# A change to a kernel

A Trainium2 kernel in Tile. Each change is traced through the code before it is run; then its result is given, and at the end why.

## The inputs

From the reference program:

~~~python
kernel_name = 'mk_perceiver_d2_seqx_r4_5b85a5'
~~~

The reference program's inputs, by name, type and shape:

~~~text
x: float32 [64, 64, 256]
ctx_1024: float32 [64, 256, 256]
mask_BxS2_ik0: int32 [64, 256]
L0_xattn_Wq: float32 [256, 256]
L0_xattn_bq: float32 [256]
L0_xattn_Wk: float32 [256, 256]
L0_xattn_bk: float32 [256]
L0_xattn_Wv: float32 [256, 256]
L0_xattn_bv: float32 [256]
L0_xattn_Wo: float32 [256, 256]
L0_xattn_bo: float32 [256]
L0_attn_context: float32 [2, 512, 192]
L0_attn_Wq: float32 [256, 1024]
L0_attn_Wk: float32 [192, 1024]
L0_attn_Wv: float32 [192, 1024]
L0_attn_Wout: float32 [1024, 256]
L0_attn_bout: float32 [256]
L0_ffn_ew: float32 [6, 3]
L0_ffn_act_w: float32 [6]
L0_ffn_We: float32 [20, 256, 256]
L0_ffn_be: float32 [20, 256]
L0_ffn_Wq: float32 [6, 256, 256]
L0_ffn_Wk: float32 [6, 256, 256]
L0_ffn_Wv: float32 [6, 256, 256]
L0_ffn_Wo: float32 [6, 256, 256]
L0_ffn_ln_g: float32 [256]
L0_ffn_ln_b: float32 [256]
L1_attn_A: float32 [16]
L1_attn_W_b: float32 [16, 256]
L1_attn_b_b: float32 [16]
L1_attn_W_c: float32 [256, 16]
L1_attn_b_c: float32 [256]
L1_attn_D: float32 [256]
L1_attn_W_t: float32 [1, 256]
L1_attn_b_t: float32 [1]
L1_attn_W_o: float32 [256, 256]
L1_attn_b_o: float32 [256]
L1_ffn_W_fc: float32 [1024, 256]
L1_ffn_b_fc: float32 [1024]
L1_ffn_A_fc: float32 [16, 256]
L1_ffn_B_fc: float32 [1024, 16]
L1_ffn_W_proj: float32 [256, 1024]
L1_ffn_b_proj: float32 [256]
L1_ffn_A_proj: float32 [16, 1024]
L1_ffn_B_proj: float32 [256, 16]
~~~

## The kernel

This version passes the check below. Parts that the changes do not touch are left out, as marked.

~~~python
import math
from contextlib import ExitStack
import concourse.bass as bass
import concourse.tile as tile
from concourse import mybir
from concourse.masks import make_identity
from concourse._compat import with_exitstack
class Event:
    def __init__(self):
        self.t = None
class Res:
    def __init__(self, n):
        self.free = [0.0] * n
class Thread:
    def __init__(self, gen, prio):
        self.gen, self.prio, self.ready, self.src, self.req, self.done = gen, prio, 0.0, None, None, Event()
class Sched:
    ENGINES = ("PE", "ACT", "DVE", "POOL", "Q")
    OF = {"PE": "PE", "ACT": "ACT", "DVE": "DVE", "POOL": "POOL", "Q": "Q", "A": "ACT"}
# ... lines 20 to 22 left out
        self.dma = self.dge = 0.0
# ... lines 24 to 34 left out
    def spawn(self, gen, prio=None):
        th = Thread(gen, self.n if prio is None else prio)
        self.n += 1
        if self.cur is not None:
            th.ready, th.src = self.cur.ready, self.cur.src
        self.threads.append(th)
        self._step(th)
        return th
    def curprio(self):
        return self.cur.prio
    def rel(self, r):
        r.free.append(self.cur.ready)
    def delay(self, ns):
        self.cur.ready += ns
    def set(self, ev):
        ev.t = self.cur.ready
    def _step(self, th, val=None):
        prev, self.cur = self.cur, th
        try:
            th.req = th.gen.send(val)
        except StopIteration:
            th.req = None
            th.done.t = th.ready
            self.threads.remove(th)
        self.cur = prev
    def _grant(self):
        moved = True
        while moved:
            moved = False
            for th in sorted(self.threads, key=lambda t: t.prio):
                r = th.req
                if isinstance(r, Thread):
                    r = r.done
# ... lines 68 to 71 left out
                elif isinstance(r, Event):
# ... lines 73 to 77 left out
                if t > th.ready:
                    th.ready, th.src = t, "DVE"
                self._step(th)
                moved = True
    def run(self):
        while True:
# ... lines 84 to 87 left out
            for th in self.threads:
                r = th.req
# ... lines 90 to 93 left out
                for o in r:
                    t = th.ready + self.lat(th.src, o[0])
# ... lines 96 to 100 left out
                    key = (t, th.prio, t + o[1])
                    if best is None or key < best[0]:
                        best = (key, th, o)
            if best is None:
                raise RuntimeError("deadlock: " + str([(t.prio, t.gen.__name__, t.req) for t in self.threads]))
            (s, _, _), th, o = best
            if isinstance(th.req, list):
                start = lambda o: max(th.ready + self.lat(th.src, o[0]), self.eng[self.OF[o[0]]])
                o = min(th.req, key=lambda o: start(o) + o[1])
# ... lines 110 to 113 left out
            if e in "QA":
# ... lines 115 to 118 left out
                th.ready, th.src = (self.dma + 930 if x else t + 640), None
            else:
                self.eng[e] = s + c
                th.ready, th.src = s + c, e
            self.busy[self.OF[e]] += c if e != "A" else 200
            self.log.append((s, c, e, th.gen.__name__, th.prio))
            self._step(th, e)
F32 = mybir.dt.float32
F32R = mybir.dt.float32r
BF16 = mybir.dt.bfloat16
F16 = mybir.dt.float16
I32 = mybir.dt.int32
AF = mybir.ActivationFunctionType
ALU = mybir.AluOpType
AX = mybir.AxisListType
PSUM = bass.MemoryType.PSUM
LN_EPS = 1e-5
PSCALE = 14.0 * math.log(2.0)
def PE(n, cols=512):
# ... lines 138 to 143 stand in the diff
    return "DVE", 1.042 * n + 66 + 61 * ap
def DVEF(n):
    return "DVE", 0.521 * n + 68
def POOL(n):
    return "POOL", 2.1 * n + 40
def Q(kb=64, wait=True):
    return "Q", 640.0, kb * 2.84, wait
def QT(kb):
    return "Q", 350.0 + kb * 3.5, kb * 3.5, True
class Ctx:
    def __init__(self, tc, es):
        self.tc, self.nc = tc, tc.nc
        self.s = Sched()
        nc = self.nc
        cp = es.enter_context(tc.tile_pool(name="const", bufs=1))
        self.ident = cp.tile([128, 128], F32, name="ident")
        make_identity(nc, self.ident)
# ... lines 161 to 164 left out
    def dma(self, out, in_, eng=None):
        if out.dtype == F32R:
            out = f(out)
        if in_.dtype == F32R:
            in_ = f(in_)
        (eng or self.nc.sync).dma_start(out, in_)
# ... lines 171 to 173 left out
class Buf:
    def __init__(self, k, es, name, bufs, shape, dtype=F32, space=None):
        kw = {"space": space} if space else {}
        self.pool = es.enter_context(k.tc.tile_pool(name=name, bufs=bufs, **kw))
        self.name, self.shape, self.dtype, self.res, self.k = name, shape, dtype, Res(bufs), k
    def get(self):
        yield self.res
        return self.pool.tile(self.shape, self.dtype, name=self.name)
    def on(self, op):
        yield op[0], op[1], self.res
        return self.pool.tile(self.shape, self.dtype, name=self.name)
    def rel(self):
        self.k.s.rel(self.res)
def f(ap):
    return ap.bitcast(F32)
def split_sb(k, hi, lo, src, n):
# ... lines 190 to 192 left out
    k.nc.vector.tensor_tensor(lo, src, f(hi), ALU.subtract)
def split_any(k, hi, lo, src, n):
    if (yield [DVEF(n), ACT(n)]) == "ACT":
        k.nc.scalar.copy(hi, src)
    else:
        k.nc.vector.tensor_copy(hi, src)
    w = yield [DVE(n), POOL(n)]
    (k.nc.vector if w == "DVE" else k.nc.gpsimd).tensor_tensor(lo, src, f(hi), ALU.subtract)
def split_ps(k, hi, lo, ps, n, bias=None, scale=None):
    nc = k.nc
    ap = bias is not None or scale is not None
    hf = f(hi) if hi.dtype == F32R else hi
    yield ACT(n, ap)
    if bias is not None:
        nc.scalar.activation(hi, ps, AF.Identity, bias=bias)
    elif scale is not None:
        nc.scalar.activation(hi, ps, AF.Copy, scale=scale)
    else:
        nc.scalar.copy(hi, ps)
    yield DVE(n, ap)
    if bias is not None:
        nc.vector.scalar_tensor_tensor(lo, ps, bias, hf, ALU.add, ALU.subtract)
    elif scale is not None:
        nc.vector.scalar_tensor_tensor(lo, ps, scale, hf, ALU.mult, ALU.subtract)
    else:
        nc.vector.tensor_tensor(lo, ps, hf, ALU.subtract)
def mm3(k, out, lhs, rhs, start=True, stop=True):
    n = len(lhs)
    for i, ((ah, al), (bh, bl)) in enumerate(zip(lhs, rhs)):
        k.nc.tensor.matmul(out, ah, bh, start=start and i == 0, stop=False)
        k.nc.tensor.matmul(out, ah, bl, start=False, stop=False)
        k.nc.tensor.matmul(out, al, bh, start=False, stop=stop and i == n - 1)
def layernorm(k, pool, xn, x, n):
# ... lines 226 to 233 left out
    yield "POOL", 800
    nc.gpsimd.tensor_scalar(rs, mv[:, :, 1], LN_EPS, None, ALU.add)
    nc.gpsimd.tensor_tensor(rs, rs, k.mhalf[:, :n], ALU.pow)
    for t in range(n):
        yield "DVE", 323
        nc.vector.tensor_scalar(xn[:, t], x[:, t], mv[:, t, 0:1], rs[:, t:t + 1], ALU.subtract, ALU.mult)
def transpose_split(k, b1, hi, lo, src, n):
    for c in range(2):
        ps = (yield from b1.on(PE(n, 128)))[:, :n * 128]
        for t in range(n):
            k.nc.tensor.transpose(ps[:, t * 128:(t + 1) * 128], src[:, t, c * 128:(c + 1) * 128], k.ident)
        yield from split_ps(k, hi[:, c], lo[:, c], ps, n * 128)
        b1.rel()
def load_wT(k, wp, tp, b1, name, w, n_out, n_in, perm=None):
# ... lines 248 to 260 left out
    for c in range(ni):
        for o0 in range(0, no, 4):
            m = min(4, no - o0)
            ps = yield from b1.on(PE(m, 128))
            for o in range(o0, o0 + m):
                nc.tensor.transpose(ps[:, (o - o0) * 128:(o - o0 + 1) * 128], nat[:, o, c * 128:(c + 1) * 128], k.ident)
            cs = slice(o0 * 128, (o0 + m) * 128)
            yield from split_ps(k, hi[:, c, cs], lo[:, c, cs], ps[:, :m * 128], m * 128)
# ... lines 269 to 285 left out
def load_hl(k, tp, hi, lo, dram, n, scale=None):
# ... lines 287 to 290 left out
    if scale is not None:
        yield DVEF(n)
        k.nc.vector.tensor_scalar(t, t, scale, None, ALU.mult)
    sh = lambda a: a if len(a.shape) == 2 else a.rearrange("p c d -> p (c d)")
    yield from split_sb(k, sh(hi), sh(lo), t, n)
class Ring:
    def __init__(self, tiles):
        self.tiles, self.res = list(tiles), Res(len(tiles))
    def get(self):
        yield self.res
        return self.tiles.pop(0)
    def rel(self, k, t):
        self.tiles.append(t)
        k.s.rel(self.res)
P1 = dict(NB=2,NK=2,xg=2,xn=2,xh=2,qh=1,cn=2,ch=3,kh=1,vr=2,e=5,mx=2,pT=6,o=3,oh=2,xo=3,b1=8,t=4)
def stage1(k, x_in, x_out, ctx, mask, wq, bq, wk, bk, wv, bv, wo, bo, nu=32):
    nc, tc, s = k.nc, k.tc, k.s
    es = ExitStack()
    with es:
        pool = lambda name, bufs, **kw: es.enter_context(tc.tile_pool(name=name, bufs=bufs, **kw))
        wp = pool("s1w", 1)
        b1 = Buf(k, es, "b1", P1["b1"], [128, 512], F32, PSUM)
# ... lines 313 to 373 left out
        with tc.tile_pool(name="s1t", bufs=P1["t"]) as tp:
# ... lines 375 to 399 left out
        vrp = Buf(k, es, "vr", P1["vr"], [128, 2, 8, 32])
        ep = Buf(k, es, "e", P1["e"], [128, 2, 2, 128])
        ptp = Buf(k, es, "pT", P1["pT"], [128, 2, 2, 2, 128], F16)
# ... lines 403 to 406 left out
        sp = pool("s1s", 6)
        psc = wp.tile([128, 1], F32, name="psc")
# ... lines 409 to 414 left out
        left = {}
        def qgroup(g):
# ... lines 417 to 428 left out
            for m in range(2):
                ps = (yield from b1.on(PE(7, 256)))[:, :256]
                ms = slice(m * 128, m * 128 + 128)
                nc.tensor.matmul(ps, W["bq"][:, ms], k.ones[:, :256], start=True, stop=False)
                mm3(k, ps, [(wh[:, c, ms], wl[:, c, ms]) for c in range(2)], [(xh[:, c], xl[:, c]) for c in range(2)], start=False)
                pv = ps.rearrange("p (u b s) -> p u b s", u=2, b=2)
# ... lines 435 to 457 left out
        def values(u, chl):
# ... lines 459 to 463 left out
            for t2 in range(2):
# ... lines 465 to 469 left out
                pv = ps.rearrange("p (t a d) -> p t a d", t=2, d=32)
# ... lines 471 to 483 left out
        def unit(u):
# ... lines 485 to 496 left out
            for m in range(2):
                ps = yield from b1.on(PE(6))
                ms = slice(m * 128, m * 128 + 128)
# ... lines 500 to 519 left out
        def maxima(u, b, j2, mx):
            qs, ks = qst[u % NB], kst[u % NK]
            sc = (yield from b1.on(PE(2, 256))).rearrange("p (j s) -> p j s", j=2)
# ... lines 523 to 527 left out
        def chain(u, b, j2, pt):
            qs, ks = qst[u % NB], kst[u % NK]
            sc = (yield from b1.on(PE(4, 128))).rearrange("p (j c s) -> p j c s", j=2, c=2)
# ... lines 531 to 547 left out
        def half(u, b, h, o):
            vv = vvs[u % NV]
            pts, ths = [], []
# ... lines 551 to 558 left out
            for j in range(4):
                if j == 0:
                    av = (yield from b1.on(op())).rearrange("p (j d) -> p j d", j=4)
# ... lines 562 to 578 left out
        def attend(u):
            yield qready[u]
            yield kready[u]
            mx = sp.tile([128, 16], F32, name="mx")
            ths = [s.spawn(maxima(u, b, j2, mx), prio=s.curprio()) for b in range(2) for j2 in range(4)]
# ... lines 584 to 599 left out
            os, ths = [], []
# ... lines 601 to 641 left out
def stage2(k, x_in, x_out, context, wq, wk, wv, wout, bout, ng=8):
    nc, tc, s = k.nc, k.tc, k.s
    es = ExitStack()
    with es:
        pool = lambda name, bufs, **kw: es.enter_context(tc.tile_pool(name=name, bufs=bufs, **kw))
        wp = pool("s2w", 1)
# ... lines 648 to 654 left out
        with ExitStack() as es2:
            b1 = Buf(k, es2, "b1", 8, [128, 512], F32, PSUM)
            t1 = es2.enter_context(tc.tile_pool(name="s2t1", bufs=1))
            wlp = Buf(k, es2, "wld", 2, [128, 1024])
            cn = t1.tile([128, 8, 192], F32, name="cn")
            cT = t1.tile([128, 2, 2, 1024], F32R, name="cT")
# ... lines 661 to 665 left out
            def ctx_():
# ... lines 667 to 675 left out
                for t2 in range(2):
                    for c, m in parts:
# ... lines 678 to 680 left out
                        cs = slice(512 * t2, 512 * t2 + 512)
                        yield from split_ps(k, cT[:m, 0, c, cs], cT[:m, 1, c, cs], ps[:m], 512)
                        b1.rel()
            def weight(i, nm, w):
                t = wld[nm] = t1.tile([128, 2, 1024], F32, name="w" + nm)
                hl = whl[nm] = wqs if nm == "q" else t1.tile([128, 2, 2, 1024], F32R, name="hl" + nm)
# ... lines 687 to 740 left out
            def project(hi, lo, lhs, rhs, ths, scale):
                for t in ths:
                    yield t
                ps = yield from b1.on(PE(6))
                mm3(k, ps, [cl(*lhs[:1], c, lhs[1]) for c in range(2)], [cl(*rhs[:1], c, rhs[1]) for c in range(2)])
                yield from split_ps(k, hi, lo, ps, 512, scale=scale)
                b1.rel()
            def prep():
# ... lines 749 to 754 left out
                for h in range(8):
                    for n in range(2):
                        ns = slice(512 * n, 512 * n + 512)
                        s.spawn(project(kT[:, h, 0, ns], kT[:, h, 1, ns], (whl["k"], slice(h * 128, h * 128 + 128)),
                                        (cT, ns), (tc_, tw["k"], ts), ksc))
                for t in range(8):
                    for n in range(2):
                        ns = slice(512 * n, 512 * n + 512)
                        s.spawn(project(vv[:, t, 0, ns], vv[:, t, 1, ns], (cT, slice(t * 128, t * 128 + 128)),
                                        (whl["v"], ns), (tc_, tw["v"], ts), vsc))
            evm = [Event() for _ in range(4)]
            s.spawn(prep())
            s.run()
        b1 = Buf(k, es, "b1", 1, [128, 512], F32, PSUM)
        scp = Buf(k, es, "sc", 2, [128, 1024], F32, PSUM)
        avp = Buf(k, es, "av", 1, [128, 512], F32, PSUM)
        acp = Buf(k, es, "acc", 1, [128, 4, 256], F32, PSUM)
        xnp = Buf(k, es, "xn", P2["xn"], [128, 4, 256])
        xhp = Buf(k, es, "xhl", P2["xh"], [128, 2, 2, 512], F32R)
        qp = Buf(k, es, "q", P2["q"], [128, 2, 512], F16)
        ep = Buf(k, es, "e", P2["e"], [128, 1024])
        pp = Buf(k, es, "p", P2["p"], [128, 2, 1024], F16)
        ptp = Buf(k, es, "pT", P2["pT"], [128, 2, 8, 256], F16)
        otp = Buf(k, es, "ot", P2["ot"], [128, 2, 512], F32R)
        xop = Buf(k, es, "xo", P2["xo"], [128, 4, 256])
        sp = pool("s2s", 6)
        xready = [Event() for _ in range(ng)]
        accs, xs, xos = {}, {}, {}
        def norm(g):
# ... lines 784 to 786 left out
            yield from layernorm(k, sp, xn, xn, 4)
# ... lines 788 to 790 left out
            s.set(xready[g])
        def tile_(g, h, qt, q, pT):
            sc = yield from scp.on(PE(6))
            qs = slice(128 * qt, 128 * qt + 128)
            for n in range(2):
                ns = slice(512 * n, 512 * n + 512)
                mm3(k, sc[:, ns], [(q[:, 0, qs], q[:, 1, qs])], [(kT[:, h, 0, ns], kT[:, h, 1, ns])])
            mx = sp.tile([128, 1], F32, name="mx")
            yield DVE(1024)
            nc.vector.tensor_reduce(mx, sc, AX.X, ALU.max, negate=True)
            yield "POOL", 262
            nc.gpsimd.tensor_scalar(mx, mx, esc, None, ALU.mult)
            e = yield from ep.get()
            rs = sp.tile([128, 1], F32, name="rs")
            yield "ACT", 1184
            nc.scalar.activation(e, sc, AF.Exp, bias=mx, scale=esc, accum_out=rs)
            scp.rel()
            yield "DVE", 271
            nc.vector.tensor_scalar(rs, rs, 2.0 ** -14, None, ALU.mult)
            nc.vector.reciprocal(rs, rs)
            p = yield from pp.get()
            yield ACT(1024, 1)
            nc.scalar.activation(p[:, 0], e, AF.Copy, scale=rs)
            yield DVE(1024, 1)
            nc.vector.scalar_tensor_tensor(p[:, 1], e, rs, p[:, 0], ALU.mult, ALU.subtract)
            ep.rel()
            yield QT(512)
            ps = slice(128 * (qt % 2), 128 * (qt % 2) + 128)
            nc.sync.dma_start_transpose(pT.rearrange("p l c q -> p (l c) q")[:, :, ps], p.rearrange("p l s -> p (l s)"))
            pp.rel()
        def head(g, h, prev):
# ... lines 822 to 825 left out
            hs = slice(128 * h, 128 * h + 128)
            mm3(k, ps, [(wqs[:, 0, c, hs], wqs[:, 1, c, hs]) for c in range(2)], [(xhl[:, 0, c], xhl[:, 1, c]) for c in range(2)])
            if h == 7:
                xhp.rel()
            yield from split_ps(k, q[:, 0], q[:, 1], ps, 512, scale=qsc)
            b1.rel()
            yield from attend(g, h, q, prev)
        def attend(g, h, q, prev):
            if h == 7:
                res = s.spawn(residual(g))
            pts, ths = [], []
            for q2 in range(2):
                pT = yield from ptp.get()
                pts.append(pT)
                ths.append([s.spawn(tile_(g, h, 2 * q2 + i, q, pT), prio=s.curprio() + 0.1 * q2) for i in range(2)])
            av = None
            for q2 in range(2):
                for t in ths[q2]:
# ... lines 844 to 846 left out
                if av is None:
                    av = yield from avp.get()
                pT = pts[q2]
                out = av[:, 256 * q2:256 * q2 + 256]
                n = 0
                for a, b in ((0, 0), (0, 1), (1, 0)):
                    for c in range(8):
                        if c % 4 == 0:
                            yield PE16(4, 256)
                        nc.tensor.matmul(out, vv[:, c, b, 128 * h:128 * h + 128], pT[:, a, c], start=n == 0, stop=n == 23)
                        n += 1
                ptp.rel()
            ot = yield from otp.get()
            yield from split_ps(k, ot[:, 0], ot[:, 1], av, 512, scale=vinv)
# ... lines 861 to 869 left out
            for t in range(4):
                ts = slice(128 * t, 128 * t + 128)
                yield PE(3, 256)
                mm3(k, acc[:, t], [(ot[:, 0, ts], ot[:, 1, ts])], [(wos[:, 0, h], wos[:, 1, h])], start=False, stop=h == 7 and t % 2 == 1)
            otp.rel()
            if h == 7:
# ... lines 876 to 878 left out
                nc.vector.tensor_tensor(xo, xo, acc, ALU.add)
# ... lines 880 to 886 left out
            k.dma(xo, x_in[g * 512:(g + 1) * 512].rearrange("(t p) d -> p t d", p=128))
        def main():
            prev = None
            for g in range(ng):
                s.spawn(norm(g), prio=100 * g)
                for h in range(8):
                    prev = s.spawn(head(g, h, prev), prio=100 * g + 10 * h + 1)
            return
            yield
        s.spawn(main())
        s.run()
NODES = 6
EDGES = []
_l = 0
for _c in range(NODES):
    _n = min(_c + 1, 5)
# ... lines 903 to 927 stand in the diff
            nc.sync.dma_start(gb[:, 0], ln_g.unsqueeze(0).to_broadcast([128, 256]))
            nc.sync.dma_start(gb[:, 1], ln_b.unsqueeze(0).to_broadcast([128, 256]))
            bcol = t1.tile([128, 20, 2], F32, name="bcol")
            for c in range(2):
                nc.sync.dma_start(bcol[:, :, c], be[:, 128 * c:128 * c + 128].rearrange("e p -> p e"))
            flat = lambda a: a.rearrange("p c d -> p (c d)")
            def nat(tp, w, n):
                t = tp.tile([128, 2, 256], F32, name="nat" + n)
                yield Q(256)
                k.dma(t, w.rearrange("(c p) d -> p c d", p=128))
                return t
            def col(w, v, out, scale=None, add=None):
                ps = yield from b1.on(("PE", 500))
                for m in range(2):
                    for c in range(2):
                        nc.tensor.matmul(ps[:, 2 * m:2 * m + 1], w[:, c, 128 * m:128 * m + 128], v[:, c:c + 1], start=c == 0, stop=c == 1)
                yield DVE(2)
                pv = ps[:, 0:4].rearrange("p (a b) -> p a b", b=2)[:, :, 0]
                if scale is None:
                    nc.vector.tensor_copy(out, pv)
                elif add is None:
                    nc.vector.tensor_scalar(out, pv, scale, None, ALU.mult)
                else:
                    nc.vector.scalar_tensor_tensor(out, pv, scale, add, ALU.mult, ALU.add)
                b1.rel()
            def prep(c, tp):
                eq, ek, ev = EDGES[c][:3]
                e0, e1, e2, ac = sc[:, 3 * c:3 * c + 1], sc[:, 3 * c + 1:3 * c + 2], sc[:, 3 * c + 2:3 * c + 3], sc[:, 18 + c:19 + c]
                def put(j, ps=None, sb=None, scale=None):
                    o = tp.tile([128, 2, 512], F32R, name="put")
                    if ps is not None:
                        yield from split_ps(k, o[:, 0], o[:, 1], ps, 512, scale=scale)
                        b1.rel()
                    else:
                        t = flat(sb)
                        yield DVEF(512)
                        nc.vector.tensor_scalar(t, t, scale, None, ALU.mult)
# ... lines 965 to 967 left out
                def fold(j, e, w, scale):
# ... lines 969 to 974 left out
                    for m in range(2):
                        for i in range(2):
                            nc.tensor.transpose(ps[:, 256 * m + 128 * i:256 * m + 128 * i + 128], we[:, i, 128 * m:128 * m + 128], k.ident)
                    yield from split_ps(k, flat(eh[:, 0]), flat(eh[:, 1]), ps, 512)
                    b1.rel()
                    for i in range(2):
# ... lines 981 to 984 left out
                        mm3(k, ps[:, 256 * i:256 * i + 256], [(eh[:, 0, m, 128 * i:128 * i + 128], eh[:, 1, m, 128 * i:128 * i + 128]) for m in range(2)],
                            [(xh[:, 0, m], xh[:, 1, m]) for m in range(2)])
                    yield from put(j, ps=ps, scale=scale)
                    return wx, we
                wx, we = yield from fold(1, eq, Wq[c], e0)
                yield from col(wx, bcol[:, eq], bias[:, c, 1], scale=e0)
                yield from put(0, sb=we, scale=e0)
                wx, _ = yield from fold(2, ek, Wk[c], e1)
                yield from col(wx, bcol[:, ek], bias[:, c, 2], scale=e1)
                wx, _ = yield from fold(3, ev, Wv[c], e2)
                bv = tp.tile([128, 2], F32, name="bv")
                yield from col(wx, bcol[:, ev], bv, scale=e2)
# ... lines 997 to 1000 left out
                if c < NODES - 1:
                    yield from col(wo, bv, bias[:, c, 0], scale=ac, add=bq)
                else:
                    ps = yield from b1.on(("PE", 2000))
                    for m in range(2):
                        nc.tensor.matmul(ps[:1, :256], bv[:, m:m + 1], wo[:, m], start=m == 0, stop=m == 1)
                    ber = tp.tile([1, 256], F32, name="ber")
                    yield Q(1)
                    k.dma(ber, be[eq:eq + 1])
                    yield DVE(512)
                    nc.vector.tensor_scalar(ber, ber, e0[:1], None, ALU.mult)
                    nc.vector.scalar_tensor_tensor(ber, ps[:1, :256], ac[:1], ber, ALU.mult, ALU.add)
                    b1.rel()
                    R["row"] = yield from row_hl(k, wp, tp, "brow", ber, 256)
                yield from put(4, sb=wo, scale=ac)
# ... lines 1016 to 1040 stand in the diff
        yp = Buf(k, es, "y", 1, [128, 256])
        sp = pool("s3s", 6)
        flight = Res(P3["S"])
        waves, n = [], 0
        while n < ng:
            m = P3["S"]
            m = min(m, ng - n)
            waves.append(list(range(n, n + m)))
            n += m
        wave_of = {g: w for w, gs in enumerate(waves) for g in gs}
        Wt, Wev, Wleft = {}, {}, {}
        for w, gs in enumerate(waves):
            for c in range(NODES):
                for j in range(5):
                    Wev[w, c, j] = Event()
                    Wleft[w, c, j] = len(gs)
        def weights():
            for w in range(len(waves)):
                for c in range(NODES):
                    for j in (2, 3, 1, 0, 4):
                        t = yield from wb.get()
                        s.delay(2000)
                        yield Q(512)
                        k.dma(t, wdr[c, :, j].rearrange("p l (c d) -> p l c d", c=2))
                        Wt[w, c, j] = t
                        s.set(Wev[w, c, j])
        def wget(g, c, j):
            w = wave_of[g]
            yield Wev[w, c, j]
            return Wt[w, c, j]
        def wdone(g, c, j):
            w = wave_of[g]
            Wleft[w, c, j] -= 1
            if Wleft[w, c, j] == 0:
                wb.rel()
        hl = lambda t, c, cs=slice(None): (t[:, 0, c, cs], t[:, 1, c, cs])
        def sub(g):
            P0 = 10000 * wave_of[g] + 10 * (g - waves[wave_of[g]][0])
            nodes, ready = {}, {c: Event() for c in range(-1, NODES)}
            uses = {c: 0 for c in range(-1, NODES)}
            for c in range(NODES):
                uses[EDGES[c][3]] += 3
                uses[EDGES[c][4]] += 1
# ... lines 1084 to 1119 stand in the diff
                yield started[c]
                yield ready[n]
# ... lines 1122 to 1242 stand in the diff
            yield flight
            t0 = g * 256
            x = yield from xp.get()
            yield Q(256)
            k.dma(x, x_in[t0:t0 + 256].rearrange("(t p) d -> p t d", p=128))
            yield from layernorm(k, sp, x, x, 2)
            nodes[-1] = yield from npool.get()
            yield from transpose_split(k, b1, nodes[-1][:, 0], nodes[-1][:, 1], x, 2)
            xp.rel()
            s.set(ready[-1])
# ... lines 1253 to 1272 stand in the diff
                if c < NODES - 1:
                    nodes[c] = yield from npool.get()
                    for m in range(2):
                        ps = (yield from b1.on(PE(12, 256)))[:, 0:256]
                        ms = slice(128 * m, 128 * m + 128)
                        mm3(k, ps, [hl(w0, q, ms) for q in range(2)] + [hl(w4, q, ms) for q in range(2)],
                            [hl(nodes[n], q) for q in range(2)] + [hl(cT, q) for q in range(2)])
                        yield from split_ps(k, nodes[c][:, 0, m], nodes[c][:, 1, m], ps, 256, bias=bias[:, c, 0, m:m + 1])
                        b1.rel()
                    used(n)
                    ctp.rel()
                    s.set(ready[c])
                else:
                    for p in range(2):
                        ts = slice(128 * p, 128 * p + 128)
                        if p == 0:
# ... lines 1289 to 1293 left out
                        mm3(k, out, [hl(nodes[n], q, ts) for q in range(2)] + [hl(cT, q, ts) for q in range(2)],
                            [hl(w0, q) for q in range(2)] + [hl(w4, q) for q in range(2)], start=False)
                    used(n)
                    ctp.rel()
                wdone(g, c, 0)
                wdone(g, c, 4)
            for p in range(2):
                out = ps[:, 256 * p:256 * p + 256]
                st = sp.tile([128, 6], F32, name="st")
                mv = sp.tile([128, 2], F32, name="mv")
                rs = sp.tile([128, 1], F32, name="rs")
# ... lines 1305 to 1307 left out
                yield "POOL", 900
                nc.gpsimd.tensor_scalar(rs, mv[:, 1:2], 1e-6, None, ALU.add)
# ... lines 1310 to 1315 left out
                nc.vector.tensor_scalar(y, out, mv[:, 0:1], rs, ALU.subtract, ALU.mult)
                yield POOL(256)
                nc.gpsimd.tensor_tensor(y, y, gb[:, 0], ALU.mult)
                yield POOL(256)
                nc.gpsimd.tensor_tensor(xo, xo, gb[:, 1], ALU.add)
                yield POOL(256)
                nc.gpsimd.tensor_tensor(xo, xo, y, ALU.add)
# ... lines 1323 to 1327 left out
        def main():
            s.spawn(weights(), prio=-1)
            for g in range(ng):
                s.spawn(sub(g), prio=10000 * wave_of[g] + 10 * (g - waves[wave_of[g]][0]))
# ... lines 1332 to 1335 left out
P4=dict(tail=2,NX=3,NZ=2,NH=2,xg=4,xn=3,cn=3,cT=2,cv=2,e=3,xT=2,sm=1,g=3)
MAGIC = 12582912.0
def stage4(k, x_in, x_out, ctx, A, W_b, b_b, W_c, b_c, D, W_t, b_t, W_o, b_o,
           W_fc, b_fc, A_fc, B_fc, W_proj, b_proj, A_proj, B_proj, ng=8):
    nc, tc, s = k.nc, k.tc, k.s
    es = ExitStack()
    with es:
        pool = lambda name, bufs, **kw: es.enter_context(tc.tile_pool(name=name, bufs=bufs, **kw))
        wp = pool("s4w", 1)
        b1 = Buf(k, es, "b1", 8, [128, 512], F32, PSUM)
# ... lines 1346 to 1354 left out
        col = lambda v: v.rearrange("(p o) -> p o", o=1)
        with ExitStack() as es2:
            tp = es2.enter_context(tc.tile_pool(name="s4t", bufs=2))
            t1 = es2.enter_context(tc.tile_pool(name="s4t1", bufs=1))
            def ssm():
# ... lines 1360 to 1367 left out
                for d, v in ((dc, D.rearrange("(c p) -> p c", p=128)), (bc, b_c.rearrange("(c p) -> p c", p=128)),
                             (wc, W_c.rearrange("(c p) n -> p c n", p=128)), (bo, b_o.rearrange("(o d) -> o d", o=1)),
                             (nat[0:16], W_b), (nat[32:48], W_t.to_broadcast([16, 256])), (small[:, 0:1], col(b_b)),
                             (small[:, 1:2], b_t.unsqueeze(0).to_broadcast([16, 1])), (small[:, 2:3], col(A))):
# ... lines 1372 to 1379 left out
                nc.vector.tensor_tensor(wo, f(woh), f(wol), ALU.add)
# ... lines 1381 to 1386 left out
                for c in range(2):
                    nc.tensor.transpose(ps[:, 48 * c:48 * c + 48], nat[:, 128 * c:128 * c + 128], k.ident[:48, :48])
                pv = ps[:, 0:96].rearrange("p (c n) -> p c n", c=2)
                yield from split_ps(k, wbt[:, 0], wbt[:, 1], pv, 96)
# ... lines 1391 to 1396 left out
                yield from split_ps(k, yst[0:16], yst[64:80], ps[:16, 0:256], 256)
                yield DVE(256)
                nc.vector.tensor_copy(yst[32:48], f(yst[0:16]))
                bs = tp.tile([1, 256], F32, name="bs")
                yield DVE(256)
                nc.vector.tensor_tensor(bs, ps[:1, 256:512], bo, ALU.add)
                b1.rel()
                r = yield from row_hl(k, tp, tp, "ybias", bs, 256)
                yield Q(1)
                k.dma(yst[96:98], r)
            def scale_of(m, o):
                c = t1.tile([128, 6], F32, name="sc" + o)
# ... lines 1409 to 1414 left out
                V.tensor_tensor(h[:, 1:2], c[:, 0:1], f(h[:, 0:1]), ALU.subtract)
                V.scalar_tensor_tensor(e, f(h[:, 0:1]), -127.0, m, ALU.mult, ALU.add)
                V.scalar_tensor_tensor(e, f(h[:, 1:2]), -127.0, e, ALU.mult, ALU.add)
                V.scalar_tensor_tensor(c[:, 0:1], e, 1.0 / 127.0, c[:, 0:1], ALU.mult, ALU.add)
                V.tensor_copy(h[:, 0:1], c[:, 0:1])
                V.tensor_tensor(h[:, 1:2], c[:, 0:1], f(h[:, 0:1]), ALU.subtract)
                V.reciprocal(c[:, 3:4], c[:, 0:1])
# ... lines 1422 to 1451 left out
            def weight(W, B_, A_, no, ni, out, o):
# ... lines 1453 to 1460 left out
                mx = t1.tile([128, 4], F32, name="mx" + o)
                cs, count = [], []
                def piece(i):
                    r0, nr, c0 = (2 * i, 2, 0) if ni == 256 else (i // 2, 1, 512 * (i % 2))
# ... lines 1465 to 1545 left out
        ep = Buf(k, es, "e", P4["e"], [128, 256])
# ... lines 1547 to 1550 left out
        sp = pool("s4s", 6)
        hl = lambda t, c, cs=slice(None): (t[:, 0, c, cs], t[:, 1, c, cs])
        def pair(g, p, xg):
# ... lines 1554 to 1569 left out
            cT = yield from chp.get()
# ... lines 1571 to 1577 left out
            sc = (yield from b1.on(PE(12, 256)))[:, 0:256]
            n = 0
            win = lambda t, l, c, b: t[:, l, c].rearrange("p b s -> p (b s)")[:, 64 * b:64 * b + 128]
            for b in range(2):
                bs = slice(256 * b, 256 * b + 256)
# ... lines 1583 to 1588 left out
            mx = sp.tile([128, 1], F32, name="mx")
# ... lines 1590 to 1605 left out
            av = (yield from b1.on(PE(12, 256)))[:, 0:256]
# ... lines 1607 to 1634 left out
        def group(g):
            xg = yield from xp.get()
            ths = [s.spawn(pair(g, p, xg), prio=s.curprio() + p) for p in range(4)]
# ... lines 1638 to 1677 left out
            def hidden(m):
                ps = yield from b1.on(PE(6))
                ms = slice(128 * m, 128 * m + 128)
# ... lines 1681 to 1688 left out
                (nc.gpsimd if w == "POOL" else nc.vector).tensor_tensor(hid[:, 1, m], gl, f(hid[:, 0, m]), ALU.subtract)
                gp.rel()
            ths = [s.spawn(hidden(m)) for m in range(8)]
# ... lines 1692 to 1746 left out
~~~

## The check

Each version is built for the chip and then run in the instruction-level simulator with its race detector on. The run must end, and the outputs must be finite and agree with the reference within bounds. A version can fail by a data race, a semaphore race, a deadlock, NaN or inf, wrong values, a read of memory that it has not written, or a refusal by the build. The simulator fills memory that was never written with NaN and refuses most reads of bytes that still belong to an earlier tile. Tile gives a tile its slot at its first write; tiles of one tag take their slots in the order in which the code first writes them, while other ready work may be reordered; a deadlock over slots is found when the kernel is built.

## Change 1, to the kernel above

~~~diff
--- before.py
+++ after.py
@@ -138,6 +138,8 @@
     return "PE", n * max(108.7, cols / 2.4)
 def PE16(n, cols):
     return "PE", n * max(17.0, cols / 2.4 + 2.5)
+def PES(n, cols):
+    return "PE", 400.0 + n * cols * 4 / 2.4 / 4
 def ACT(n, ap=0):
     return "ACT", 0.833 * n + 55 + 93 * ap
 def DVE(n, ap=0):
@@ -903,25 +905,23 @@
     EDGES.append((_l + _n - 1, _l, _l + _n // 2, _c - 1, _c - _n, _c - _n + _n // 2))
     _l += _n
 RS32 = 32 ** -0.5
-P3 = dict(S=4, qz=3, ke=2, vn=3, wt=6, e=2, p=2, pT=2, kc=2, b1=8, node=16)
+P3 = dict(S=4, qc=4, kc=5, vn=5, wt=6, e=3, pT=4, b1=4, node=16)
 def stage3(k, x_in, x_out, ew, act_w, We, be, Wq, Wk, Wv, Wo, ln_g, ln_b, ng=16):
     nc, tc, s = k.nc, k.tc, k.s
     es = ExitStack()
     with es:
         pool = lambda name, bufs, **kw: es.enter_context(tc.tile_pool(name=name, bufs=bufs, **kw))
         wp = pool("s3w", 1)
-        b1 = Buf(k, es, "b1", P3["b1"], [128, 512], F32, PSUM)
         wdr = pool("s3d", 1, space=bass.MemoryType.DRAM).tile([NODES, 128, 5, 2, 512], F32R, name="wdr")
         bias = wp.tile([128, NODES, 3, 2], F32, name="bias")
         gb = wp.tile([128, 2, 256], F32, name="gb")
-        psc = wp.tile([128, 1], F32, name="psc")
-        nc.vector.memset(psc, PSCALE)
         eps6 = wp.tile([128, 1], F32, name="eps6")
         nc.vector.memset(eps6, 1e-6)
         R = {}
         with ExitStack() as es2:
             tps = [es2.enter_context(tc.tile_pool(name=f"s3t{c}", bufs=1)) for c in range(NODES)]
             t1 = es2.enter_context(tc.tile_pool(name="s3t1", bufs=1))
+            b1 = Buf(k, es2, "b1", 8, [128, 512], F32, PSUM)
             sc = t1.tile([128, 24], F32, name="sc")
             nc.sync.dma_start(sc[:, 0:18], ew.rearrange("a b -> (a b)").unsqueeze(0).to_broadcast([128, 18]))
             nc.sync.dma_start(sc[:, 18:24], act_w.unsqueeze(0).to_broadcast([128, 6]))
@@ -1016,25 +1016,18 @@
             for c in range(NODES):
                 s.spawn(prep(c, tps[c]))
             s.run()
-        qzr = Ring([wp.tile([128, 2, 4, 128], F32R, name=f"qz{i}") for i in range(P3["qz"])])
-        ker = Ring([wp.tile([128, 4, 4, 256], F32R, name=f"ke{i}") for i in range(P3["ke"])])
-        vnr = Ring([wp.tile([128, 2, 3, 8, 33], BF16, name=f"vn{i}") for i in range(P3["vn"])])
-        ppr = Ring([wp.tile([128, 2, 8, 2, 64], F16, name=f"p{i}") for i in range(P3["p"])])
-        for t in qzr.tiles + ker.tiles:
-            nc.gpsimd.memset(f(t), 0.0)
-        for t in ppr.tiles:
-            nc.gpsimd.memset(t, 0.0)
+        vnr = Ring([wp.tile([128, 2, 8, 33], F32, name=f"vn{i}") for i in range(P3["vn"])])
         for t in vnr.tiles:
-            nc.gpsimd.memset(t, 0.0)
-            nc.gpsimd.memset(t[:, :, 0, :, 32:33], 1.0)
+            nc.gpsimd.memset(t[:, :, :, 32:33], 1.0)
         wb = Buf(k, es, "wt", P3["wt"], [128, 2, 2, 256], F32R)
         npool = Buf(k, es, "node", P3["node"], [128, 2, 2, 256], F32R)
-        kcp = Buf(k, es, "kc", P3["kc"], [128, 4, 256], F32R)
-        vrp = Buf(k, es, "vr", 2, [128, 8, 32])
-        ep = Buf(k, es, "e", P3["e"], [128, 8, 64])
-        ptp = Buf(k, es, "pT", P3["pT"], [128, 2, 8, 128], F16)
-        op = Buf(k, es, "o", 2, [128, 8, 32])
-        o3p = Buf(k, es, "o33", 2, [128, 8, 33])
+        b1 = Buf(k, es, "b1", P3["b1"], [128, 512], F32, PSUM)
+        scp = Buf(k, es, "sc", 1, [128, 4, 512], F32, PSUM)
+        kcp = Buf(k, es, "kc", P3["kc"], [128, 2, 256])
+        qcp = Buf(k, es, "qc", P3["qc"], [128, 2, 256])
+        ep = Buf(k, es, "e", P3["e"], [128, 4, 4, 64])
+        ptp = Buf(k, es, "pT", P3["pT"], [128, 4, 128])
+        op = Buf(k, es, "o", 2, [128, 4, 4, 32])
         ctp = Buf(k, es, "cT", 2, [128, 2, 2, 256], F32R)
         xp = Buf(k, es, "x", 1, [128, 2, 256])
         xop = Buf(k, es, "xo", 1, [128, 256])
@@ -1084,36 +1077,36 @@
                 uses[EDGES[c][5]] += 1
             kev = {c: Event() for c in range(NODES)}
             vev = {c: Event() for c in range(NODES)}
-            vcnt = {c: [] for c in range(NODES)}
-            qev = {(c, m): Event() for c in range(NODES) for m in range(2)}
-            cev = {c: Event() for c in range(NODES)}
+            qev = {c: Event() for c in range(NODES)}
             started = {c: Event() for c in range(NODES + 1)}
             ke, qz, vs = {}, {}, {}
             def used(n):
                 uses[n] -= 1
                 if uses[n] == 0:
                     npool.rel()
+            def project(c, n, j, out, m, i, done):
+                ms = slice(128 * m, 128 * m + 128)
+                ps = (yield from b1.on(PE(6, 256)))[:, 0:256]
+                w = Wt[wave_of[g], c, j]
+                mm3(k, ps, [hl(w, q, ms) for q in range(2)], [hl(nodes[n], q) for q in range(2)])
+                done()
+                col = bias[:, c, i, m:m + 1]
+                if (yield [ACT(256, 1), DVE(256, 1)]) == "ACT":
+                    nc.scalar.activation(out[:, m], ps, AF.Identity, bias=col)
+                else:
+                    nc.vector.tensor_scalar(out[:, m], ps, col, None, ALU.add)
+                b1.rel()
             def keys(c):
                 n = EDGES[c][4]
                 yield started[c]
                 yield ready[n]
-                w = yield from wget(g, c, 2)
-                kc = yield from kcp.get()
-                for m in range(2):
-                    ps = (yield from b1.on(PE(6, 256)))[:, 0:256]
-                    ms = slice(128 * m, 128 * m + 128)
-                    mm3(k, ps, [hl(w, q, ms) for q in range(2)], [hl(nodes[n], q) for q in range(2)])
-                    yield from split_ps(k, kc[:, 2 * m], kc[:, 2 * m + 1], ps, 256, bias=bias[:, c, 2, m:m + 1])
-                    b1.rel()
+                yield from wget(g, c, 2)
+                t = ke[c] = yield from kcp.get()
+                nop = lambda: None
+                yield from project(c, n, 2, t, 0, 2, nop)
+                yield from project(c, n, 2, t, 1, 2, nop)
                 used(n)
                 wdone(g, c, 2)
-                t = ke[c] = yield from ker.get()
-                s.delay(500)
-                for h in range(4):
-                    yield Q(128, h == 3)
-                    r = slice(32 * h, 32 * h + 32)
-                    k.dma(t[r, :, h], kc[r])
-                kcp.rel()
                 s.set(kev[c])
             def values(c):
                 n = EDGES[c][5]
@@ -1122,121 +1115,103 @@
                 w = yield from wget(g, c, 3)
                 vn = vs[c] = yield from vnr.get()
                 for p in range(2):
-                    r = yield from vrp.get()
                     ts = slice(128 * p, 128 * p + 128)
                     ps = (yield from b1.on(PE(6, 256)))[:, 0:256]
                     mm3(k, ps, [hl(nodes[n], q, ts) for q in range(2)], [hl(w, q) for q in range(2)])
-                    s.spawn(split3(c, vn, p, ps, r, vcnt[c]), prio=s.curprio())
+                    pv = ps.rearrange("p (h d) -> p h d", d=32)
+                    if (yield [ACT(256), DVE(256)]) == "ACT":
+                        nc.scalar.copy(vn[:, p, :, 0:32], pv)
+                    else:
+                        nc.vector.tensor_copy(vn[:, p, :, 0:32], pv)
+                    b1.rel()
                 used(n)
                 wdone(g, c, 3)
-            def split3(c, vn, p, ps, r, cnt):
-                pv = ps.rearrange("p (h d) -> p h d", d=32)
-                v = [vn[:, p, j, :, 0:32] for j in range(3)]
-                yield ACT(256)
-                nc.scalar.copy(v[0], pv)
-                yield DVE(256)
-                nc.vector.tensor_tensor(r, pv, v[0], ALU.subtract)
-                b1.rel()
-                yield "ACT", 313.0
-                nc.scalar.copy(v[1], r)
-                yield "POOL", 640
-                nc.gpsimd.tensor_tensor(v[2], r, v[1], ALU.subtract)
-                vrp.rel()
-                cnt.append(p)
-                if len(cnt) == 2:
-                    s.set(vev[c])
-            def queries(c, m):
+                s.set(vev[c])
+            def queries(c):
                 n = EDGES[c][3]
                 yield ready[n]
-                w = yield from wget(g, c, 1)
-                t = qz[c, m] = yield from qzr.get()
-                ps = (yield from b1.on(PE(6, 256)))[:, 0:256]
-                ms = slice(128 * m, 128 * m + 128)
-                mm3(k, ps, [hl(w, q, ms) for q in range(2)], [hl(nodes[n], q) for q in range(2)])
+                yield from wget(g, c, 1)
+                t = qz[c] = yield from qcp.get()
+                ths = [s.spawn(project(c, n, 1, t, m, 1, lambda: used(n)), prio=s.curprio()) for m in range(2)]
+                for th in ths:
+                    yield th
                 used(n)
-                if m == 1:
-                    wdone(g, c, 1)
-                pv = ps.rearrange("p (b s) -> p b s", b=4)
-                yield from split_ps(k, t[:, 0, :, 0:64], t[:, 1, :, 0:64], pv, 256, bias=bias[:, c, 1, m:m + 1])
+                wdone(g, c, 1)
+                s.set(qev[c])
+            def attention(c, box):
+                yield kev[c]
+                yield qev[c]
+                q_, k_ = qz[c], ke[c]
+                sc = yield from scp.on(PES(32, 64))
+                for b in range(4):
+                    bs = slice(64 * b, 64 * b + 64)
+                    for m in range(2):
+                        for i in range(4):
+                            r = slice(32 * i, 32 * i + 32)
+                            nc.tensor.matmul(sc[64 * m:64 * m + 64, i, bs], q_[r, m, bs], k_[r, m, bs], start=True, stop=True)
+                qcp.rel()
+                kcp.rel()
+                sv = sc[:, :, 0:256].rearrange("p i (b s) -> p i b s", b=4)
+                mx = sp.tile([128, 4, 4], F32, name="mx")
+                yield DVE(1024)
+                nc.vector.tensor_reduce(mx, sv, AX.X, ALU.max)
+                e = yield from ep.get()
+                yield DVE(1024)
+                nc.vector.tensor_tensor(e, sv, mx.unsqueeze(3).to_broadcast([128, 4, 4, 64]), ALU.subtract)
+                scp.rel()
+                yield ACT(1024)
+                nc.scalar.activation(e, e, AF.Exp, scale=RS32)
+                ths, pts = [], []
+                def transposed(p, pT):
+                    ps = yield from b1.on(PE(4, 128))
+                    for i in range(4):
+                        nc.tensor.transpose(ps[:, 128 * i:128 * i + 128], e[:, i, 2 * p:2 * p + 2].rearrange("p b s -> p (b s)"), k.ident)
+                    if (yield [ACT(512), DVE(512)]) == "ACT":
+                        nc.scalar.copy(pT.rearrange("p i s -> p (i s)"), ps)
+                    else:
+                        nc.vector.tensor_copy(pT.rearrange("p i s -> p (i s)"), ps)
+                    b1.rel()
+                for p in range(2):
+                    pT = yield from ptp.get()
+                    pts.append(pT)
+                    ths.append(s.spawn(transposed(p, pT), prio=s.curprio()))
+                for t in ths:
+                    yield t
+                ep.rel()
+                yield vev[c]
+                vn = vs[c]
+                avs = []
+                for b in range(2):
+                    avs.append((yield from b1.get()))
+                yield PES(32, 33)
+                for p in range(2):
+                    for i in range(4):
+                        for b in range(2):
+                            for m in range(2):
+                                r, ms = slice(64 * b, 64 * b + 64), slice(64 * m, 64 * m + 64)
+                                c0 = 33 * (4 * p + i)
+                                nc.tensor.matmul(avs[b][ms, c0:c0 + 33], pts[p][r, i, ms], vn[r, p, 4 * m + i], start=True, stop=True)
+                ptp.rel()
+                ptp.rel()
+                vnr.rel(k, vn)
+                o = yield from op.get()
+                for b in range(2):
+                    av = avs[b][:, 0:264].rearrange("p (x d) -> p x d", d=33)
+                    r = sp.tile([128, 8], F32, name="r")
+                    yield "DVE", 460
+                    nc.vector.reciprocal(r, av[:, :, 32])
+                    nc.vector.tensor_tensor(o.rearrange("p (a b) i d -> p b a i d", b=2)[:, b], av[:, :, 0:32].rearrange("p (a i) d -> p a i d", a=2),
+                                            r.rearrange("p (a i) -> p a i", a=2).unsqueeze(3).to_broadcast([128, 2, 4, 32]), ALU.mult)
+                    b1.rel()
+                cT = yield from ctp.get()
+                ps = yield from b1.on(PE(4, 128))
+                for b in range(4):
+                    nc.tensor.transpose(ps[:, 128 * b:128 * b + 128], o[:, b].rearrange("p i d -> p (i d)"), k.ident)
+                op.rel()
+                view = lambda t: t.rearrange("p m (b s) -> p b m s", b=4)
+                yield from split_ps(k, view(cT[:, 0]), view(cT[:, 1]), ps.rearrange("p (b m s) -> p b m s", b=4, m=2), 512)
                 b1.rel()
-                s.set(qev[c, m])
-            def pair(c, p, cT, left):
-                yield kev[c]
-                for m in range(2):
-                    yield qev[c, m]
-                    q_, k_ = qz[c, m], ke[c]
-                    if m == 0:
-                        sc = (yield from b1.on(PE(6, 256))).rearrange("p (m h s) -> p m h s", m=2, h=4)
-                    else:
-                        yield PE(6, 256)
-                    n = 0
-                    for b in range(2):
-                        q0 = (2 * p + b) * 128 - 64 * b
-                        qv = [q_[:, l].rearrange("p b s -> p (b s)")[:, q0:q0 + 128] for l in range(2)]
-                        kv = [k_[:, 2 * m + l, :, (2 * p + b) * 64:(2 * p + b) * 64 + 64] for l in range(2)]
-                        for a, d in ((0, 0), (0, 1), (1, 0)):
-                            nc.tensor.matmul(sc[:, m], qv[a], kv[d], start=n == 0, stop=n == 5)
-                            n += 1
-                    left[m] -= 1
-                    if left[m] == 0:
-                        qzr.rel(k, q_)
-                        if m == 1:
-                            ker.rel(k, k_)
-                sc = sc.rearrange("p m h s -> p (m h) s")
-                mx = sp.tile([128, 8], F32, name="mx")
-                yield DVE(512)
-                nc.vector.tensor_reduce(mx, sc, AX.X, ALU.max)
-                e = yield from ep.get()
-                yield DVE(512)
-                nc.vector.tensor_tensor(e, sc, mx.unsqueeze(2).to_broadcast([128, 8, 64]), ALU.subtract)
-                b1.rel()
-                yield "ACT", 613.0
-                nc.scalar.activation(e, e, AF.Exp, bias=psc, scale=RS32)
-                P = yield from ppr.get()
-                hb = [(slice(64 * b, 64 * b + 64), b) for b in range(2)]
-                for r, b in hb:
-                    yield ACT(512)
-                    nc.scalar.copy(P[r, 0, :, b], e[r])
-                for r, b in hb:
-                    yield POOL(512)
-                    nc.gpsimd.tensor_tensor(P[r, 1, :, b], e[r], P[r, 0, :, b], ALU.subtract)
-                ep.rel()
-                pT = yield from ptp.get()
-                yield QT(512)
-                nc.sync.dma_start_transpose(pT.rearrange("p l h q -> p (l h) q"), P.rearrange("p l h b s -> p (l h b s)"))
-                ppr.rel(k, P)
-                yield vev[c]
-                o3 = yield from o3p.get()
-                for h2 in range(2):
-                    av = (yield from b1.on(PE16(4, 165))).rearrange("p (h d) -> p h d", h=4)
-                    for h in range(4):
-                        nc.tensor.matmul(av[:, h, 0:99], pT[:, 0, 4 * h2 + h], vs[c][:, p, :, 4 * h2 + h], start=h == 0, stop=False)
-                        nc.tensor.matmul(av[:, h, 0:66], pT[:, 1, 4 * h2 + h], vs[c][:, p, 0:2, 4 * h2 + h], start=False, stop=h == 3)
-                    yield DVE(396)
-                    nc.vector.tensor_reduce(o3[:, 4 * h2:4 * h2 + 4], av[:, :, 0:99].rearrange("p h (k d) -> p h d k", k=3), AX.X, ALU.add)
-                    b1.rel()
-                ptp.rel()
-                left[2] -= 1
-                if left[2] == 0:
-                    vnr.rel(k, vs[c])
-                r = sp.tile([128, 8], F32, name="r")
-                o = yield from op.get()
-                yield "DVE", 550
-                nc.vector.reciprocal(r, o3[:, :, 32])
-                nc.vector.tensor_tensor(o, o3[:, :, 0:32], r.unsqueeze(2).to_broadcast([128, 8, 32]), ALU.mult)
-                o3p.rel()
-                if not cT:
-                    cT.append(None)
-                    cT[0] = yield from ctp.get()
-                    s.set(cev[c])
-                yield cev[c]
-                cs = slice(128 * p, 128 * p + 128)
-                ps = (yield from b1.on(PE(2, 128)))[:, 0:256].rearrange("p (m s) -> p m s", m=2)
-                for m in range(2):
-                    nc.tensor.transpose(ps[:, m], o[:, 4 * m:4 * m + 4].rearrange("p h d -> p (h d)"), k.ident)
-                op.rel()
-                yield from split_ps(k, cT[0][:, 0, :, cs], cT[0][:, 1, :, cs], ps, 256)
-                b1.rel()
+                box.append(cT)
             for c in range(NODES):
                 s.spawn(keys(c), prio=P0 + 100 * c + 2)
                 s.spawn(values(c), prio=P0 + 100 * c + 3)
@@ -1253,20 +1228,17 @@
             s.set(started[0])
             for c in range(NODES):
                 base = P0 + 100 * c
-                for m in range(2):
-                    s.spawn(queries(c, m), prio=base + m)
-                left = [2, 2, 2]
-                ct = []
-                ths = [s.spawn(pair(c, p, ct, left), prio=base + 5 + p) for p in range(2)]
-                yield qev[c, 1]
+                s.spawn(queries(c), prio=base)
+                box = []
+                th = s.spawn(attention(c, box), prio=base + 5)
+                yield qev[c]
                 yield kev[c]
                 yield vev[c]
                 s.set(started[c + 1])
                 if c == NODES - 1:
                     s.rel(flight)
-                for t in ths:
-                    yield t
-                cT = ct[0]
+                yield th
+                cT = box[0]
                 n = EDGES[c][3]
                 w0 = yield from wget(g, c, 0)
                 w4 = yield from wget(g, c, 4)
~~~

### Trace

1. Inventory, in diff order.
 - `PES` is a new cost function only.
 - `P3` is retuned: qc=4, kc=5, vn=5, e=3, pT=4, b1=4, and wt=6 and node=16 as before.
 - Stage 3's 8-bank `b1` moves into `es2`; `psc` goes.
 - The `qz`, `ke`, `p` rings and several Bufs go. `vn` becomes F32 [128,2,8,33]. After `es2` come `b1` (4 banks), `sc` [128,4,512], `kc`, `qc`, `e`, `pT`, `o`.
 - `project` serves `keys` and `queries`; `values` copies straight into `vn`; `attention` replaces `pair`.
 - The main loop spawns one `queries` and one `attention` per node and takes `box[0]`.

2. PSUM space. Preparation uses 8 banks of [128,512] F32, inside `es2`. Afterwards there are 4 `b1` banks and one `sc` tile of 4×2048 B = 4 banks, so 8. `prep` and `col` close over the name `b1`, but `s.run()` ends preparation before the name is rebound. No overflow.

3. SBUF. The removed rings (`ke` alone 2×16 KiB) outweigh the added `kc` 10 KiB, `qc` 8 KiB, `pT` 8 KiB, `e` 12 KiB and `vn` about 10.3 KiB. A full sum is unnecessary.

4. Score matmuls: do row tiles share a bank? `sc[64 * m:64 * m + 64, i, bs]` with operands at `r = slice(32 * i, 32 * i + 32)`. The row tile is 32i, and index i steps 512 fp32, exactly one bank. First trip b=0,m=0,i=0: rows 0–31, bank 0, partitions 0–63. Middle b=1,m=1,i=2: rows 64–95, bank 2, partitions 64–127, columns 64–127. Last: rows 96–127, bank 3, columns 192–255. The Trainium skill's TensorE page admits row starts 0/32/64/96 and takes the column tile from the output start. Its PSUM page forbids different row tiles in one bank at once; each bank here has one row tile. Column tiles m=0 and m=1 may share a bank.

5. Every score matmul has `start=True, stop=True` and clears bits over its bank and quadrants, not data. Nothing accumulates, so earlier blocks survive. All 128 partitions × 4 × 256 columns are written before `sv = sc[:, :, 0:256]` is read; columns 256–511 are never read.

6. Softmax shapes. `sv` is [128,4,4,64], `mx` is [128,4,4], broadcast along s. `tensor_tensor` has one PSUM input, the other in SBUF. Exp with `scale=RS32` has argument at most 0, so each sum is at least 1. Dropping `psc` removes a factor common to numerator and denominator.

7. Transposes. `e[:, i, 2p:2p+2]` is [(m q), (b s)]; out comes [(b s), (m q)] at column 128i. Four blocks fill one bank, and `pT` [128,4,128] is fully written by either engine. `ep.rel()` follows both `yield t`.

8. Value matmuls. `avs[b][ms, c0:c0 + 33]` with `r` = 64b..64b+63: row tile b goes to its own tile `avs[b]`. First c0=0, middle (p=1,i=0) 132, last 231, ending at 264. Contraction is over the 64 keys of window 2p+b, and `vn[r, p, 4 * m + i]` is head 4m+i of those tokens. Lane 32 is the preset 1.0, giving the row sum; `values` writes only 0:32. Both operands are F32 and written.

9. Output. `o` is viewed as `p b a i d` at b: [128,2,4,32], matching x=(a i) of `av`. Transposing `o[:, b]` gives rows (i d), columns (m q). The `view` of cT is [p,b,m,s], feature 128m+32i+d, token 64b+q. That is the layout the old code produced, head 4m+i. Each operand has three free dims, within the three 3-D patterns the Trainium skill gives `tensor_tensor`.

10. `project`: `hl(w, q, ms)` and `nodes[n]` give [128,256]; bias index i is 2 for keys and 1 for queries, as before. `Wt[...]` is read after `wget` in the caller; `wdone` comes after both halves. A tensor input in PSUM with a [128,1] SBUF pointer is legal on both engines.

11. Node counts: does `used` still balance? Initial: `uses[EDGES[c][3]] += 3`. Formerly two `queries` calls plus the final `used(n)` made 3. Now `lambda: used(n)` fires twice, the retained `used(n)` in `queries` fires once, and the end of the node once: 4. So the counter reaches zero one use early. Node 3 has uses=3, so `npool.rel()` runs when queries(4) end, before the w0 product reads it. This is a true accounting fault.

12. Does it corrupt data? `npool.rel()` only returns a permit in `Res`. The actual slot is released by Tile after all accessors, later ones included, so a 17th live node waits for a slot rather than overwriting. The remaining question is a cycle. Edges: c=0 (-1,-1,-1), c=1 (0,-1,0), c=2 (1,-1,0), c=3 (2,-1,1), c=4 (3,-1,1), c=5 (4,0,2). When node 3 is written, with keys(4) already done, live nodes are 0,1,2,3: 4 per group, 16 over four groups. If keys(4) is late, a group holds 5 and the total can exceed 16.

13. In that case a blocked node write waits for node -1 of a leading group, whose last reader is keys(4), needing weight (4,2). If that waits while (2,4) holds a slot, the trailing group's matmuls free it, and where the blocked write is node 3's they likely precede it. The blocked write pins at most two of four `b1` banks. No necessary cycle shows, though whether 16 is exceeded depends on timing not computable here.

14. Permits held while waiting. `attention` takes two `pT` of 4 one at a time. A partial holder keeps an `e`, of which there are 3, so three partial holders leave one permit. Two `b1` permits are taken by threads holding both `pT`, hence at most two threads and four banks, which completes; a final-node holder releases by itself. `vn`: values(c+1) needs weight (c+1,3), likely behind all keys(c), and its group already has q, k, v of c. Emission between yields is unbroken, so first writes follow a feasible order.

15. Removed waits: `cev`, `vcnt` and per-m `qev` vanish with their users. `s.set(vev[c])` follows both copies, and `s.set(qev[c])` follows both projections. WAR on the reused `vn` is tracked by Tile.

16. Weighing. Layout, banks and arithmetic close. The riskiest new access is the row-tiled score write, closed by `sc[64 * m:64 * m + 64, i, bs]`, one bank per row tile. The surplus `used(n)` could at worst cause a slot deadlock, but no certain cycle follows. A pass is forecast, with deadlock the main alternative.

Verdict before the run: it passes the check (chance of passing: 73 in 100).

### Result

The version deadlocked.

~~~text
DeadlockException: Deadlock detected!
Tile wt_28289 (needed by I-28318, InstDMACopy from kernel.py::172) is waiting for a slot of tag 'wt' (without tag= or offset=, a tile's tag is its name) of pool 'wt' (bufs=6); all of that tag's slots are held by wt_27342, wt_27547, wt_27636, wt_27713, wt_28009, wt_28072.
Tile node_28128 (needed by I-28180, InstActivation from kernel.py::209) is waiting for a slot of tag 'node' (without tag= or offset=, a tile's tag is its name) of pool 'node' (bufs=16); all of that tag's slots are held by node_25516, node_25583, node_25758, node_25816, node_25951, node_26021, node_26237, node_26448, node_26660, node_26739, node_26958, node_27169, node_27398, node_27495, node_27694, node_27899.
Tile b1_28200 (needed by I-28201, InstMatmult from kernel.py::224) is waiting for a slot of tag 'b1' (without tag= or offset=, a tile's tag is its name) of pool 'b1' (bufs=4); all of that tag's slots are held by b1_28158, b1_28172, b1_28181, b1_28190.
If the tiles on a line above must be live at the same time, raise bufs= for their tag or give some of them another tag.
  line 1713, in kernel: with tile.TileContext(nc) as tc:
~~~

## Trying a fix

Step 11's surplus `used(n)` frees the `node` permit one use early. So node_28128 is written while sixteen `node` tiles hold every slot (bufs=16); the waits of b1_28200 (4 held) and wt_28289 (6 held) accompany it. Three calls must match `+= 3`; the one in `queries` goes.

~~~diff
--- before.py
+++ after.py
@@ -1136,5 +1136,4 @@
                 for th in ths:
                     yield th
-                used(n)
                 wdone(g, c, 1)
                 s.set(qev[c])
~~~

Two calls through `done()` and one after the final product now make three, so a permit returns only after the last reader is emitted. A group then keeps at most four nodes while its successor waits for `flight`. Stricter permits change the order of emission, which could expose a cycle among `cT`, `wt`, `kc` and the four `b1` banks. Keys of a trailing group can run without `cT` and free a weight slot, so a pass is likelier. Chance of passing: 82 in 100.

The patched version passed the check.

The passed check confirms that deleting `used(n)` cures the fault; it does not show which wait closed the cycle, and the patched version was not run on a chip. In the cause, "node_28128 is written" should read that its write waits. In the forecast, "at most four nodes" is false: before `keys(4)` and `values(4)` finish, a group can hold nodes -1 to 3, five in all. Nothing of the change is given up.

## Why change 1 failed

`Res` is the kernel's own count, and it orders the code; Tile frees a `node` slot only after its real last reader. A permit may therefore return only once that reader stands in the code. Before the change two `queries` calls and the final `used(n)` made the three uses of `uses[EDGES[c][3]] += 3`, so no tile was written into code order ahead of the readers that would free its slot.

On a chip. The build stops while the instructions are being ordered, so no program exists and nothing reaches a chip.

The trace in hindsight. Step 11 found the fault; steps 12 and 13 explained it away. Step 12 let Tile make the 17th tile wait. It did not weigh that such a wait, placed in code order before its own releasing reader, ends only if that reader can run ahead, which it cannot once it needs a slot held up behind the wait.

Step 11 worked out only node 3. The same sum for node 0 (6 uses, 7 calls) and node 1 (5 uses, 6 calls) shows permits that can return before `keys(5)` and `values(4)` read them. At the write of node 3 a group that really holds nodes 0, 1, 2 and 3 can be charged only two permits, so 16 permits can admit more than 16 live tiles.

Step 13's "pins at most two of four `b1` banks" considered one blocked thread only; the message shows all four held, and all six `wt` slots too. Step 14's "first writes follow a feasible order" holds only where permits match live tiles, which step 11 had just shown to be false for `node`. Step 14's "at most two threads" is false as well, though the messages do not turn on it: both `ptp.rel()` calls stand before the `b1.rel()` calls, so a third thread can hold both `pT` and take a bank while each of the first two still holds at least one. Step 16 then made a certain miscount the lesser outcome.

To carry over. When a change restructures the users of a counted buffer, recount every decrement against its initial value for each node, and treat a permit returned before the last read stands in the code as a possible slot deadlock wherever the pool can fill: it becomes one when that read cannot run ahead of the waiting write.
